# A change to a kernel

A Trainium2 kernel in raw Bass. Each change is traced through the code before it is run; then its result is given, and at the end why.

## The inputs

From the reference program:

~~~python
kernel_name = 'mk_vit_tower_cls_d1_tok_img768_r4_731d1c'
~~~

The reference program's inputs, by name, type and shape:

~~~text
x: float32 [32, 64, 64, 3]
cls_tok: float32 [1, 1, 192]
L0_tok_W0: float32 [192, 192]
L0_tok_b0: float32 [192]
L0_tok_W1: float32 [768, 192]
L0_tok_b1: float32 [192]
L0_tok_W2: float32 [3072, 192]
L0_tok_b2: float32 [192]
L0_attn_Wq: float32 [192, 512]
L0_attn_Wk: float32 [192, 512]
L0_attn_Wv: float32 [192, 768]
L0_attn_Wrk: float32 [32, 512]
L0_attn_r_w_bias: float32 [8, 64]
L0_attn_r_r_bias: float32 [8, 64]
L0_attn_Wo: float32 [768, 192]
L0_attn_bo: float32 [192]
L0_ffn_in_weight: float32 [768, 192]
L0_ffn_in_bias: float32 [768]
L0_ffn_out_weight: float32 [768, 192]
~~~

## The kernel

This version passes the check below. Parts that the changes do not touch are left out, as marked.

~~~python
from contextlib import ExitStack
import numpy as np
import concourse.bass as bass
from concourse import mybir
F32 = mybir.dt.float32
F32R = mybir.dt.float32r
ALU = mybir.AluOpType
ACT = mybir.ActivationFunctionType
AX = mybir.AxisListType
B, IMG, CH = 32, 64, 3
D = 192
H, KD, VD, RF = 8, 64, 96, 32
OC = H * VD // 128
HID = 768
PATCHES = (8, 16, 32)
GRIDS = tuple(IMG // p for p in PATCHES)
FIRST_TOKEN = (1, 1 + GRIDS[0] ** 2, 1 + GRIDS[0] ** 2 + GRIDS[1] ** 2)
T = FIRST_TOKEN[2] + GRIDS[2] ** 2
EPS = 1e-5
QSCALE = KD ** -0.5
KC = 2
DK = D // KC
G = 4
NQ = B // G
NT = G * T
TILE = 114
TILES = [(j * TILE, min(TILE, NT - j * TILE)) for j in range(-(-NT // TILE))]
HH = H // 2
HALVES = 2 * G
HT = HH * T
J = 4
RG = -(-T // J)
RWIN = 2 * T - 1
OQ = OC // 2 * 4
RBATCH = 4
RBATCHES = -(-RG // RBATCH)
HB = H * G
QM = H * KD // 128
MH = HID // 128
PIX = PATCHES[0] ** 2 * CH
SUB = (PATCHES[2] // PATCHES[0]) ** 2
NB = B * GRIDS[2] ** 2
KA, KB = 128, D - 128
WQ, WK, WV, WIN = 0, H * KD, 2 * H * KD, 2 * H * KD + H * VD
WCOLS = WIN + HID
RING = 4
PRE_ORDER = ([("xt", k) for k in range(KC)] + [("qk", m) for m in range(6)] + [("u", 0), ("u", 1)]
             + [("qk", m) for m in range(6, 2 * QM)] + [("rel", r) for r in range(RBATCHES)]
             + [("v", n) for n in range(2 * G)])
PRE_N = {use: n for n, use in enumerate(PRE_ORDER)}
PRE_USES = len(PRE_ORDER)
POST_WO, POST_XT, POST_UP, POST_DOWN = 0, 3, 5, 5 + MH
POST_USES = POST_DOWN + 3
LAG_SCORES, LAG_PROBS, LAG_VALUES = 1, 3, 4
PLAN = {
    (0, 0): [("v", 0), ("norm1", 0)],
    (0, 1): [("v", 1)],
    (0, 2): [("norm1", 1)],
    (1, 0): [("v", 2)],
    (1, 1): [("v", 3)],
    (1, 2): [("xt", 0)],
    (2, 0): [("qk", 0), ("qk", 1)],
    (2, 1): [("qk", 2), ("qk", 3)],
    (2, 2): [("qk", 4), ("qk", 5)],
    (3, 0): [("u", 0), ("u", 1)],
    (3, 1): [("qk", 6), ("qk", 7)],
    (3, 2): [("rel", 0), ("rel", 1)],
    (4, 0): [("wo", 0)],
    (4, 1): [("wo", 1)],
    (4, 2): [("wo", 2), ("norm2", 0)],
    (5, 0): [("rel", 2), ("rel", 3)],
    (5, 1): [("rel", 4), ("bias", 0), ("norm2", 1)],
    (5, 2): [("x2t", 0), ("rel", 5)],
    (6, 0): [("up", 0), ("up", 1)],
    (6, 1): [("up", 2), ("up", 3)],
    (6, 2): [("up", 4), ("up", 5)],
    (7, 0): [("down", 0)],
    (7, 1): [("down", 1)],
    (7, 2): [("down", 2)],
}
TAIL_WO = {0: 0, 2: 1}
OF_POST = ("wo", "norm2", "x2t", "up", "down")
assert PRE_USES % 2 == 0 and POST_USES % 2 == 0 and NB == 128
def positional_windows():
    nb = RF // 2
    rate = np.exp(np.log(T + 1) / nb).astype(np.float32)
    widths = rate ** np.arange(1, nb + 1, dtype=np.float32) - np.float32(1)
    pos = np.arange(RWIN)[None, :] - np.arange(J)[:, None] - (T - 1)
    inside = (widths[None, :, None] > np.abs(pos)[:, None, :]).astype(np.float32)
    signed = np.sign(pos)[:, None, :] * inside
    return np.concatenate([inside, signed], axis=1).reshape(J * RF, RWIN).astype(np.float32)
def build(nc, ins, out):
    with ExitStack() as ctx:
        def sb(name, shape, dtype=F32):
            return ctx.enter_context(nc.sbuf_tensor(name, shape, dtype))
        def psum(name):
            return ctx.enter_context(nc.psum_tensor(name, [128, 512], F32))
        def sem(name):
            return ctx.enter_context(nc.semaphore(name))
        b_tok = sb("b_tok", [128, 3, D])
# ... lines 101 to 104 left out
        w_rkt = sb("w_rkt", [128, HH, RF])
        rw_bias = sb("rw_bias", [128, QM])
        rr_bias = sb("rr_bias", [128, QM])
        r_diff = sb("r_diff", [128, QM])
# ... lines 109 to 114 left out
        u_bias = sb("u_bias", [J * RF, H])
# ... lines 116 to 120 left out
        v_sb = arena_v[:, :].rearrange("p (r i h v) -> p r i h v", r=2, i=G, h=H)
        w_tok2 = arena_v[0:DK, 0:KC * SUB * D].rearrange("p (k s d) -> p k s d", k=KC, s=SUB)
        arena_r = sb("arena_r", [128, 2 * HB * T])
        rel_sb = arena_r[:, :].rearrange("p (r n t) -> p r n t", r=2, n=HB)
        pix = arena_r[0:DK, 0:KC * SUB * NB].rearrange("p (k s n) -> p k s n", k=KC, s=SUB)
        k_sb = sb("k_sb", [128, 2, QM, NT])
        arena_k = k_sb[:, :, :, :].rearrange("p r m n -> p (r m n)")
        w_tok0 = arena_k[0:DK, 0:KC * D].rearrange("p (k d) -> p k d", k=KC)
        w_tok1 = arena_k[0:DK, KC * D:5 * KC * D].rearrange("p (k s d) -> p k s d", k=KC, s=4)
        TOK_TILES = SUB + 5
        arena_p = sb("arena_p", [128, 3 * RING * HT])
        tok_sb = arena_p[:, 0:TOK_TILES * D].rearrange("p (r d) -> p r d", r=TOK_TILES)
        hid = sb("hid", [128, MH, NT])
        h_in = sb("h_in", [128, 2, 3, D])
        h_bo = sb("h_bo", [128, 2, 3, D])
        ln1_stats = sb("ln1_stats", [128, 3, 6])
        ln1_mv = sb("ln1_mv", [128, 3, 2])
        ln1_rstd = sb("ln1_rstd", [128, 3])
        xn = sb("xn", [128, 3, D])
        x_hi = sb("x_hi", [128, NT], F32R)
# ... lines 141 to 161 left out
        x2_lo = sb("x2_lo", [128, NT], F32R)
        x2_b = sb("x2_b", [128, NT], F32R)
        y_sb = sb("y_sb", [128, 3, D])
        st_ps, s_ps, pt_ps, ot_ps = (psum(n) for n in ("st_ps", "s_ps", "pt_ps", "ot_ps"))
        pre_ps = [psum("pre_ps0"), psum("pre_ps1")]
        post_ps = [psum("post_ps0"), psum("post_ps1")]
        tok_ps = [pre_ps[0], pre_ps[1], post_ps[0], post_ps[1]]
        h_dram = nc.dram_tensor("h_scratch", (B, T, D), F32, kind="Internal").ap()
        h_rows = h_dram.rearrange("b t d -> (b t) d")
        out_rows = out.rearrange("b t d -> (b t) d")
        ld = {n: sem("ld_" + n) for n in (
            "w0", "pix", "w1", "w2", "btok", "qk", "v", "u", "rwb", "o", "in", "bin", "out", "const")}
        tok_mm = sem("tok_mm")
        tok_add = sem("tok_add")
        tok_wr = sem("tok_wr")
        cls_wr = sem("cls_wr")
        cleared = sem("cleared")
        w_split = sem("w_split")
        diff_done = sem("diff_done")
        x_hi_done = sem("x_hi_done")
        x2_hi_done = sem("x2_hi_done")
        u_mm = sem("u_mm")
        u_ready = sem("u_ready")
# ... lines 185 to 190 left out
        pre_full = [sem("pre_full0"), sem("pre_full1")]
        pre_evac = [sem("pre_evac0"), sem("pre_evac1")]
# ... lines 193 to 204 left out
        y_out = sem("y_out")
        block = ctx.enter_context(nc.Block())
        def wait(eng, s, value):
            if isinstance(value, int) and value <= 0:
                return
            eng.wait_ge(s, value)
        def pre_count(q, n):
            return q * (PRE_USES // 2) + (n // 2 + 1)
        def post_count(q, n):
            return q * (POST_USES // 2) + (n // 2 + 1)
        def lagged(q, par, slot, lag):
            if slot >= lag:
                return None if isinstance(q, int) and q == NQ else (q, par, slot - lag, q * HALVES + (slot - lag))
# ... lines 218 to 223 left out
        def ring(where):
            return where[2] % RING
        def dense(work, q, par, slot, part, pre, post):
            for kind, n in PLAN.get((slot, part), ()):
                if kind not in work:
# ... lines 229 to 246 left out
        def passes(eng, iteration, tail):
            iteration(0, 0, pre=True, post=False)
            with eng.Fori(1, NQ - 1, 2) as q:
                iteration(q, 1, pre=True, post=True)
                iteration(q + 1, 0, pre=True, post=True)
            iteration(NQ - 1, 1, pre=False, post=True)
            tail(NQ, 0)
        @block.sync
        def _(sp):
            def load_weights(name, c0, c1):
                sp.dma_start(w_a_raw[:, c0:c1], ins["w_a"][:, c0:c1]).then_inc(ld[name], 16)
                sp.dma_start(w_b_raw[:, c0:c1], ins["w_b"][:, c0:c1]).then_inc(ld[name], 16)
            for k in range(KC):
                sp.dma_start(w_tok0[:, k], ins["w0"][:, k]).then_inc(ld["w0"], 16)
                sp.dma_start(pix[:, k], ins["pix"][:, k]).then_inc(ld["pix"], 16)
            sp.dma_start(b_tok[:, :, :], ins["b_tok"]).then_inc(ld["btok"], 16)
            sp.dma_start(w_tok1, ins["w1"]).then_inc(ld["w1"], 16)
            for k in range(KC):
                sp.dma_start(w_tok2[:, k], ins["w2"][:, k]).then_inc(ld["w2"], 16)
            sp.dma_start(w_rkt[:, :, :], ins["w_rkt"]).then_inc(ld["u"], 16)
            sp.dma_start(rr_bias[:, :], ins["rr_bias"]).then_inc(ld["u"], 16)
            sp.dma_start(rw_bias[:, :], ins["rw_bias"]).then_inc(ld["rwb"], 16)
            sp.dma_start(ident[:, :], ins["ident"]).then_inc(ld["const"], 16)
            sp.dma_start(windows[:, :], ins["windows"]).then_inc(ld["const"], 16)
            sp.dma_start(b_o[:, :], ins["b_o"]).then_inc(ld["const"], 16)
            load_weights("qk", WQ, WV)
            load_weights("v", WV, WIN)
            sp.dma_start(w_o[:, :, :], ins["w_o"]).then_inc(ld["o"], 16)
            load_weights("in", WIN, WCOLS)
            sp.dma_start(b_in[:, :], ins["b_in"]).then_inc(ld["bin"], 16)
            sp.dma_start(w_out[:, :, :], ins["w_out"]).then_inc(ld["out"], 16)
            def load_quad(q, par):
                wait(sp, ln1_step, (q - 1) * 9)
                wait(sp, hbo_done, q - 1)
                for j, (t0, rows) in enumerate(TILES):
                    sp.dma_start(h_in[0:rows, par, j, :],
                                 h_rows[bass.ds(q * NT + t0, rows), :]).then_inc(h_ld[par], 16)
            def store_quad(q):
                for j, (t0, rows) in enumerate(TILES):
                    sp.wait_ge(post_evac[(POST_DOWN + j) % 2], post_count(q, POST_DOWN + j))
                    sp.dma_start(out_rows[bass.ds(q * NT + t0, rows), :],
                                 y_sb[0:rows, j, :]).then_inc(y_out, 16)
            sp.wait_ge(tok_wr, TOK_TILES * 2 * 16)
            sp.wait_ge(cls_wr, 16)
            sp.wait_ge(cleared, 1)
            load_quad(0, 0)
            load_quad(1, 1)
            load_quad(2, 0)
            with sp.Fori(1, NQ - 3, 1 + 1) as q:
                store_quad(q - 1)
                load_quad(q + 2, 1)
                store_quad(q)
                load_quad(q + 3, 0)
            for q in range(NQ - 3, NQ + 1):
                store_quad(q - 1)
                if q + 2 < NQ:
                    load_quad(q + 2, (q + 2) % 2)
            sp.wait_ge(y_out, NQ * 3 * 16)
        @block.gpsimd
        def _(pool):
            pool.dma_start(h_dram[:, 0, :], ins["cls"]).then_inc(cls_wr, 16)
            nc.gpsimd.memset(neg_half[:, :], -0.5)
            nc.gpsimd.memset(eps[:, :], EPS)
            for buf in (h_in, h_bo, ln1_mv, ln2_mv):
                nc.gpsimd.memset(buf[tuple(slice(None) for _ in buf.shape)], 0.0)
            nc.gpsimd.memset(h1[:, :, :], 0.0).then_inc(cleared, 1)
            nc.gpsimd.memset(zeros_bf[:, :], 0.0).then_inc(cleared, 1)
            nc.gpsimd.memset(u_diag[:, :, :, :, :], 0.0).then_inc(cleared, 1)
            step = 0
            for name, c0, c1 in (("qk", WQ, WV), ("v", WV, WIN), ("in", WIN, WCOLS)):
                pool.wait_ge(ld[name], 32)
                nc.gpsimd.tensor_copy(w_hi[:, c0:c1], w_a_raw[:, c0:c1]).then_inc(w_split, 1)
                nc.gpsimd.tensor_copy(w_bhi[:, c0:c1], w_b_raw[:, c0:c1]).then_inc(w_split, 1)
                pool.wait_ge(w_split, step + 1)
                nc.gpsimd.tensor_tensor(w_lo[:, c0:c1], w_a_raw[:, c0:c1], w_hi[:, c0:c1].bitcast(F32),
                                        ALU.subtract).then_inc(w_split, 1)
                pool.wait_ge(w_split, step + 2)
                nc.gpsimd.tensor_tensor(w_blo[:, c0:c1], w_b_raw[:, c0:c1], w_bhi[:, c0:c1].bitcast(F32),
                                        ALU.subtract).then_inc(w_split, 1)
                step += 4
            def bias(q, par, _):
                pool.wait_ge(h_ld[par], (q - par) * 24 + 48)
                wait(pool, post_evac[0], post_count(q - 2, POST_WO + 2))
                wait(pool, post_evac[1], post_count(q - 2, POST_WO + 1))
                nc.gpsimd.tensor_tensor(h_bo[:, par], h_in[:, par],
                                        b_o[:, :].unsqueeze(1).to_broadcast([128, 3, D]),
                                        ALU.add).then_inc(hbo_done, 1)
            def rstd(q, step, rstd_step, mv, out):
                pool.wait_ge(step, q * 9 + 6)
                nc.gpsimd.tensor_tensor(out[:, :], mv[:, :, 1], eps[:, :], ALU.add).then_inc(rstd_step, 1)
                pool.wait_ge(rstd_step, 2 * q + 1)
                nc.gpsimd.tensor_tensor(out[:, :], out[:, :], neg_half[:, :], ALU.pow).then_inc(rstd_step, 1)
            def normalize(where):
                if where is None:
                    return
                a, buf = where[3], ring(where)
                pool.wait_ge(recip_done, a + 1)
                wait(pool, pt_full, a - RING + 1)
                nc.gpsimd.tensor_tensor(probn[:, buf], prob[:, buf],
                                        precip[:, buf].unsqueeze(2).to_broadcast([T, HH, T]),
                                        ALU.mult).then_inc(probn_done, 1)
            work = {
                "norm1": lambda q, par, part: part or rstd(q, ln1_step, ln1_rstd_step, ln1_mv, ln1_rstd),
                "norm2": lambda q, par, part: part or rstd(q, ln2_step, ln2_rstd_step, ln2_mv, ln2_rstd),
                "bias": bias,
            }
            def iteration(q, par, pre, post):
                for slot in range(HALVES):
                    dense(work, q, par, slot, 0, pre, post)
                    dense(work, q, par, slot, 1, pre, post)
                    normalize(lagged(q, par, slot, LAG_SCORES))
                    dense(work, q, par, slot, 2, pre, post)
            def tail(q, par):
                normalize(lagged(q, par, 0, LAG_SCORES))
                work["norm2"](q - 1, 1 - par, 0)
            pool.wait_ge(ld["const"], 48)
            bias(0, 0, 0)
            work["norm1"](0, 0, 0)
            passes(pool, iteration, tail)
        @block.tensor
        def _(pe):
            def tok_tile(i, products):
                bank = tok_ps[i % 4]
                wait(pe, tok_add, i - 3)
                for n, (lhs, rhs) in enumerate(products):
                    last = nc.tensor.matmul(bank[:, 0:D], lhs, rhs, start=(n == 0),
                                            stop=(n == len(products) - 1))
                last.then_inc(tok_mm, 1)
            pe.wait_ge(ld["w0"], 32)
            pe.wait_ge(ld["pix"], 32)
            for s in range(SUB):
                tok_tile(s, [(pix[:, k, s, :], w_tok0[:, k, :]) for k in range(KC)])
            pe.wait_ge(ld["w1"], 16)
            for t in range(4):
                yb, xb = divmod(t, 2)
                tok_tile(SUB + t, [(pix[:, k, (2 * yb + ya) * 4 + 2 * xb + xa, :], w_tok1[:, k, 2 * ya + xa, :])
                                   for ya in range(2) for xa in range(2) for k in range(KC)])
            pe.wait_ge(ld["u"], 32)
            pe.wait_ge(diff_done, 1)
            for j in range(J):
                for h in range(H):
                    p = KD * (h % 2)
                    bank = (s_ps, pt_ps)[h % 2]
                    last = nc.tensor.matmul(bank[j * RF:(j + 1) * RF, h // 2:h // 2 + 1], w_rkt[p:p + KD, h // 2, :],
                                            r_diff[p:p + KD, h // 2:h // 2 + 1], start=True, stop=True)
            last.then_inc(u_mm, 1)
            pe.wait_ge(ld["w2"], 32)
            tok_tile(SUB + 4, [(pix[:, k, s, :], w_tok2[:, k, s, :]) for k in range(KC) for s in range(SUB)])
            def pre_use(q, n):
                wait(pe, pre_evac[n % 2], q * (PRE_USES // 2) + n // 2)
                return pre_ps[n % 2]
            def xt(q, par, _):
                pe.wait_ge(ln1_step, (q + 1) * 9)
                banks = [pre_use(q, PRE_N["xt", k]) for k in range(KC)]
                for k, (row, rows) in enumerate(((0, KA), (KA, KB))):
                    bank = banks[k]
                    for j, (t0, tokens) in enumerate(TILES):
                        last = nc.tensor.transpose(bank[0:rows, t0:t0 + tokens], xn[0:tokens, j, row:row + rows],
                                                   ident[0:tokens, 0:tokens])
                    last.then_inc(pre_full[PRE_N["xt", k] % 2], 1)
            def qk(q, par, m):
                n = PRE_N["qk", m]
                c = WQ + m * 128
                bank = pre_use(q, n)
                if m == 0:
                    for k in range(KC):
                        pe.wait_ge(pre_evac[PRE_N["xt", k] % 2], pre_count(q, PRE_N["xt", k]))
                passes_of = [(w_hi, x_hi), (w_hi, x_lo), (w_lo, x_hi), (w_bhi, x_b), (w_blo, x_b)]
                for i, (w, x) in enumerate(passes_of):
# ... lines 416 to 418 left out
            def v(q, par, img):
                tok = slice(img * T, (img + 1) * T)
                passes_of = [(x_hi, w_hi), (x_hi, w_lo), (x_lo, w_hi), (x_b, w_bhi), (x_b, w_blo)]
                for half in range(2):
                    n = PRE_N["v", 2 * img + half]
                    bank = pre_use(q, n)
                    c = WV + half * HH * VD
                    for i, (x, w) in enumerate(passes_of):
                        last = nc.tensor.matmul(bank[0:T, 0:HH * VD], x[:, tok], w[:, c:c + HH * VD],
                                                start=(i == 0), stop=(i == len(passes_of) - 1))
                    last.then_inc(pre_full[n % 2], 1)
# ... lines 430 to 507 left out
            def post_use(q, n):
                wait(pe, post_evac[n % 2], q * (POST_USES // 2) + n // 2)
                return post_ps[n % 2]
            def wo(q, par, j):
# ... lines 512 to 519 left out
                last.then_inc(post_full[n % 2], 1)
            def x2t(q, par, _):
                pe.wait_ge(ln2_step, (q + 1) * 9)
                banks = [post_use(q, POST_XT + k) for k in range(KC)]
                for k, (row, rows) in enumerate(((0, KA), (KA, KB))):
                    n = POST_XT + k
                    bank = banks[k]
                    for j, (t0, tokens) in enumerate(TILES):
                        last = nc.tensor.transpose(bank[0:rows, t0:t0 + tokens], x2[0:tokens, j, row:row + rows],
                                                   ident[0:tokens, 0:tokens])
                    last.then_inc(post_full[n % 2], 1)
            def up(q, par, m):
                n = POST_UP + m
                c = WIN + m * 128
                bank = post_use(q, n)
                if m == 0:
                    for k in range(KC):
                        pe.wait_ge(post_evac[(POST_XT + k) % 2], post_count(q, POST_XT + k))
                passes_of = [(w_hi, x2_hi), (w_hi, x2_lo), (w_lo, x2_hi), (w_bhi, x2_b), (w_blo, x2_b)]
                for i, (w, x) in enumerate(passes_of):
                    last = nc.tensor.matmul(bank[:, 0:NT], w[:, c:c + 128], x[:, :], start=(i == 0),
                                            stop=(i == len(passes_of) - 1))
                last.then_inc(post_full[n % 2], 1)
            def down(q, par, j):
                t0, rows = TILES[j]
                n = POST_DOWN + j
                bank = post_use(q, n)
                if j == 0:
                    for m in (MH - 2, MH - 1):
                        pe.wait_ge(post_evac[(POST_UP + m) % 2], post_count(q, POST_UP + m))
                for m in range(MH):
                    last = nc.tensor.matmul(bank[0:rows, 0:D], hid[:, m, t0:t0 + rows], w_out[:, m, :],
                                            start=(m == 0), stop=(m == MH - 1))
                last.then_inc(post_full[n % 2], 1)
            work = {"xt": xt, "qk": qk, "v": v, "u": u, "rel": rel, "wo": wo, "x2t": x2t, "up": up, "down": down}
            def iteration(q, par, pre, post):
                for slot in range(HALVES):
                    content(lagged(q, par, slot, 0))
                    dense(work, q, par, slot, 0, pre, post)
                    scores_transpose(lagged(q, par, slot, LAG_SCORES))
                    dense(work, q, par, slot, 1, pre, post)
                    probs_transpose(lagged(q, par, slot, LAG_PROBS))
                    dense(work, q, par, slot, 2, pre, post)
                    weighted_values(lagged(q, par, slot, LAG_VALUES))
            def tail(q, par):
# ... lines 565 to 576 left out
                for j in range(3):
                    down(q - 1, 1 - par, j)
            pe.wait_ge(ld["const"], 48)
            pe.wait_ge(cleared, 1)
            xt(0, 0, 0)
            pe.wait_ge(w_split, 4)
            pe.wait_ge(u_ready, 1)
            for kind, n in PRE_ORDER[KC:]:
                if kind != "v":
                    work[kind](0, 0, n)
            pe.wait_ge(w_split, 12)
            for name, count in (("o", 16), ("out", 16)):
                pe.wait_ge(ld[name], count)
            passes(pe, iteration, tail)
        @block.scalar
        def _(act):
            def xt(q, par, _):
                for k, (rows, dst) in enumerate(((KA, x_hi), (KB, x_b))):
                    n = PRE_N["xt", k]
                    act.wait_ge(pre_full[n % 2], pre_count(q, n))
                    nc.scalar.copy(dst[0:rows, :], pre_ps[n % 2][0:rows, 0:NT]).then_inc(x_hi_done, 1)
            def qk(q, par, m):
                if m >= QM:
                    return
                n = PRE_N["qk", m]
                act.wait_ge(pre_full[n % 2], pre_count(q, n))
                nc.scalar.activation(q_sb[:, par, m, :], pre_ps[n % 2][:, 0:NT], ACT.Identity,
                                     bias=rw_bias[:, m:m + 1], scale=QSCALE).then_inc(pre_evac[n % 2], 1)
            def v(q, par, img):
                n = PRE_N["v", 2 * img]
                act.wait_ge(pre_full[n % 2], pre_count(q, n))
                nc.scalar.copy(v_sb[0:T, par, img, 0:HH, :],
                               pre_ps[n % 2][0:T, 0:HH * VD]).then_inc(pre_evac[n % 2], 1)
            def rel(q, par, r):
                if r % 2:
                    return
                n = PRE_N["rel", r]
                act.wait_ge(pre_full[n % 2], pre_count(q, n))
                for o, i in rel_copies(par, r):
                    last = nc.scalar.copy(o, i)
                last.then_inc(pre_evac[n % 2], 1)
            def exponentials(where):
                if where is None:
                    return
                a = where[3]
                act.wait_ge(s_evac, a + 1)
                wait(act, probn_done, a - RING + 1)
                nc.scalar.activation(prob[:, ring(where)], shifted[:, a_parity(where)],
                                     ACT.Exp).then_inc(exp_done, 1)
            def probs_copy(where):
                if where is None:
                    return
                a, buf = where[3], ring(where)
                act.wait_ge(pt_full, a + 1)
                wait(act, ot_full, a - RING + 1)
                nc.scalar.copy(pt_sb[:, buf], pt_ps[0:T, 0:HT]).then_inc(pt_evac, 1)
            def outputs_copy(where):
# ... lines 634 to 641 left out
            def x2t(q, par, _):
                for k, (rows, dst) in enumerate(((KA, x2_hi), (KB, x2_b))):
                    n = POST_XT + k
                    act.wait_ge(post_full[n % 2], post_count(q, n))
                    nc.scalar.copy(dst[0:rows, :], post_ps[n % 2][0:rows, 0:NT]).then_inc(x2_hi_done, 1)
            def up(q, par, m):
                n = POST_UP + m
                act.wait_ge(post_full[n % 2], post_count(q, n))
                nc.scalar.activation(hid[:, m, :], post_ps[n % 2][:, 0:NT], ACT.Gelu,
                                     bias=b_in[:, m:m + 1]).then_inc(post_evac[n % 2], 1)
            work = {"xt": xt, "qk": qk, "v": v, "rel": rel, "x2t": x2t, "up": up}
            def iteration(q, par, pre, post):
                for slot in range(HALVES):
                    dense(work, q, par, slot, 0, pre, post)
                    exponentials(lagged(q, par, slot, LAG_SCORES))
                    dense(work, q, par, slot, 1, pre, post)
                    probs_copy(lagged(q, par, slot, LAG_PROBS))
                    dense(work, q, par, slot, 2, pre, post)
                    outputs_copy(lagged(q, par, slot, LAG_VALUES))
# ... lines 661 to 664 left out
                    if slot < LAG_PROBS:
                        probs_copy(lagged(q, par, slot, LAG_PROBS))
                    outputs_copy(lagged(q, par, slot, LAG_VALUES))
                x2t(q - 1, 1 - par, 0)
                for m in range(MH):
                    up(q - 1, 1 - par, m)
            for i in range(TOK_TILES):
                act.wait_ge(tok_add, i + 1)
                scale, first = (0, 0) if i < SUB else (1, SUB) if i < SUB + 4 else (2, SUB + 4)
                side = GRIDS[scale] // GRIDS[2]
                ys, xs = divmod(i - first, side)
                rows = h_dram[:, FIRST_TOKEN[scale]:FIRST_TOKEN[scale] + GRIDS[scale] ** 2, :]
                rows = rows.rearrange("b (Y y X x) d -> y x Y X b d", Y=2, X=2, y=side)[ys, xs]
                for Y in range(2):
                    act.dma_start(rows[Y], tok_sb[64 * Y:64 * Y + 64, i, :]).then_inc(tok_wr, 16)
            xt(0, 0, 0)
            act.wait_ge(ld["rwb"], 16)
            for kind, n in PRE_ORDER[KC:]:
                if kind in ("qk", "rel"):
                    work[kind](0, 0, n)
            act.wait_ge(ld["bin"], 16)
            passes(act, iteration, tail)
        @block.vector
        def _(dve):
            dve.wait_ge(ld["btok"], 16)
            for i in range(TOK_TILES):
                if i == SUB:
                    dve.wait_ge(ld["u"], 32)
                    dve.wait_ge(ld["rwb"], 16)
                    nc.vector.tensor_tensor(r_diff[:, :], rr_bias[:, :], rw_bias[:, :],
                                            ALU.subtract).then_inc(diff_done, 1)
                scale = 0 if i < SUB else 1 if i < SUB + 4 else 2
                dve.wait_ge(tok_mm, i + 1)
                nc.vector.tensor_tensor(tok_sb[:, i, :], tok_ps[i % 4][:, 0:D], b_tok[:, scale, :],
                                        ALU.add).then_inc(tok_add, 1)
            dve.wait_ge(u_mm, 1)
            for half, bank in enumerate((s_ps, pt_ps)):
                last = nc.vector.tensor_copy(u_bias[:, half::2], bank[:, 0:HH])
            last.then_inc(u_ready, 1)
            def aggregate(q, step, stats, mv):
                dve.wait_ge(step, q * 9 + 3)
                nc.vector.memset(spare[:, :], 0.0)
                for j, (_, rows) in enumerate(TILES):
                    nc.vector.bn_aggr(mv[0:rows, j, :], stats[0:rows, j, :]).then_inc(step, 1)
            def normalize(q, step, rstd_step, src, mv, rstd, dst):
                dve.wait_ge(rstd_step, 2 * (q + 1))
                for j, (_, rows) in enumerate(TILES):
                    nc.vector.tensor_scalar(dst[0:rows, j, :], src[0:rows, j, :], mv[0:rows, j, 0:1],
                                            rstd[0:rows, j:j + 1], ALU.subtract, ALU.mult).then_inc(step, 1)
            def norm1(q, par, part):
                if part == 0:
                    dve.wait_ge(h_ld[par], (q - par) * 24 + 48)
                    for j, (_, rows) in enumerate(TILES):
                        nc.vector.bn_stats(ln1_stats[0:rows, j, :], h_in[0:rows, par, j, :]).then_inc(ln1_step, 1)
                    aggregate(q, ln1_step, ln1_stats, ln1_mv)
                else:
                    normalize(q, ln1_step, ln1_rstd_step, h_in[:, par], ln1_mv, ln1_rstd, xn)
            def xt(q, par, _):
                for k, (src, dst) in enumerate(((x_hi, x_lo[:, :]), (x_b, x_b[KB:2 * KB, :]))):
                    n = PRE_N["xt", k]
                    rows = (KA, KB)[k]
                    dve.wait_ge(x_hi_done, 2 * q + (k + 1))
                    nc.vector.tensor_tensor(dst, pre_ps[n % 2][0:rows, 0:NT], src[0:rows, :].bitcast(F32),
                                            ALU.subtract).then_inc(pre_evac[n % 2], 1)
            def qk(q, par, m):
                if m < QM:
                    return
                n = PRE_N["qk", m]
                dve.wait_ge(pre_full[n % 2], pre_count(q, n))
                nc.vector.tensor_copy(k_sb[:, par, m - QM, :], pre_ps[n % 2][:, 0:NT]).then_inc(pre_evac[n % 2], 1)
            def v(q, par, img):
                n = PRE_N["v", 2 * img + 1]
                dve.wait_ge(pre_full[n % 2], pre_count(q, n))
                nc.vector.tensor_copy(v_sb[0:T, par, img, HH:H, :].rearrange("p h v -> p (h v)"),
                                      pre_ps[n % 2][0:T, 0:HH * VD]).then_inc(pre_evac[n % 2], 1)
            def u(q, par, half):
                n = PRE_N["u", half]
                dve.wait_ge(pre_full[n % 2], pre_count(q, n))
                for j in range(J):
                    count = len(range(j, T, J))
                    rows = slice(j * RF, (j + 1) * RF)
                    heads = slice(half, H, 2)
                    ps = pre_ps[n % 2][rows, 0:HH * G * RG].rearrange("p (h i g) -> p h i g", h=HH, i=G)
                    by_head = u_bias[rows, heads].unsqueeze(2).unsqueeze(3).to_broadcast([RF, HH, G, count])
                    last = nc.vector.tensor_tensor(u_diag[rows, j, heads, :, 0:count], ps[:, :, :, 0:count],
                                                   by_head, ALU.add)
                last.then_inc(pre_evac[n % 2], 1)
            def rel(q, par, r):
                if r % 2 == 0:
                    return
                n = PRE_N["rel", r]
                dve.wait_ge(pre_full[n % 2], pre_count(q, n))
                for o, i in rel_copies(par, r):
                    last = nc.vector.tensor_copy(o, i)
                last.then_inc(pre_evac[n % 2], 1)
            def scores_add(where):
                if where is None:
# ... lines 762 to 789 left out
            def wo(q, par, j):
# ... lines 791 to 795 left out
                nc.vector.tensor_tensor(h1[0:rows, j, :], post_ps[n % 2][0:rows, 0:D], h_bo[0:rows, par, j, :],
                                        ALU.add).then_inc(post_evac[n % 2], 1)
                dve.wait_ge(post_evac[n % 2], post_count(q, n))
                nc.vector.bn_stats(ln2_stats[0:rows, j, :], h1[0:rows, j, :]).then_inc(ln2_step, 1)
            def norm2(q, par, part):
                if part == 0:
                    aggregate(q, ln2_step, ln2_stats, ln2_mv)
                else:
                    normalize(q, ln2_step, ln2_rstd_step, h1, ln2_mv, ln2_rstd, x2)
            def x2t(q, par, _):
                for k, (src, dst) in enumerate(((x2_hi, x2_lo[:, :]), (x2_b, x2_b[KB:2 * KB, :]))):
                    n = POST_XT + k
                    rows = (KA, KB)[k]
                    dve.wait_ge(x2_hi_done, 2 * q + (k + 1))
                    nc.vector.tensor_tensor(dst, post_ps[n % 2][0:rows, 0:NT], src[0:rows, :].bitcast(F32),
                                            ALU.subtract).then_inc(post_evac[n % 2], 1)
            def down(q, par, j):
                rows = TILES[j][1]
                n = POST_DOWN + j
                if j == 0:
                    wait(dve, y_out, q * 48)
                dve.wait_ge(post_full[n % 2], post_count(q, n))
                nc.vector.tensor_tensor(y_sb[0:rows, j, :], post_ps[n % 2][0:rows, 0:D], h1[0:rows, j, :],
                                        ALU.add).then_inc(post_evac[n % 2], 1)
            work = {"norm1": norm1, "xt": xt, "qk": qk, "v": v, "u": u, "rel": rel, "wo": wo, "norm2": norm2,
                    "x2t": x2t, "down": down}
            def iteration(q, par, pre, post):
                for slot in range(HALVES):
                    scores_add(lagged(q, par, slot, 0))
                    dense(work, q, par, slot, 0, pre, post)
                    scores_shift(lagged(q, par, slot, LAG_SCORES))
                    dense(work, q, par, slot, 1, pre, post)
                    prob_sums(lagged(q, par, slot, LAG_SCORES))
                    dense(work, q, par, slot, 2, pre, post)
# ... lines 830 to 833 left out
                    wo(q - 1, 1 - par, j)
                norm2(q - 1, 1 - par, 0)
                norm2(q - 1, 1 - par, 1)
                x2t(q - 1, 1 - par, 0)
                for j in range(3):
                    down(q - 1, 1 - par, j)
            dve.wait_ge(cleared, 3)
            norm1(0, 0, 0)
            norm1(0, 0, 1)
            xt(0, 0, 0)
            for kind, n in PRE_ORDER[KC:]:
                if kind != "v":
                    work[kind](0, 0, n)
            passes(dve, iteration, tail)
def kernel(x, cls_tok, L0_tok_W0, L0_tok_b0, L0_tok_W1, L0_tok_b1, L0_tok_W2, L0_tok_b2, L0_attn_Wq, L0_attn_Wk,
# ... lines 849 to 853 left out
    p = PATCHES[0]
    def chunked(w):
        return a(w).reshape(KC, DK, -1).transpose(1, 0, 2)
    def patch_weight(w, side):
        w = a(w).reshape(side, p, side, p, CH, D).transpose(1, 3, 4, 0, 2, 5)
        return w.reshape(KC, DK, side * side, D).transpose(1, 0, 2, 3)
    pix = a(x).reshape(B, 2, 4, p, 2, 4, p, CH).transpose(3, 6, 7, 2, 5, 1, 4, 0)
    wide = np.concatenate([a(L0_attn_Wq), a(L0_attn_Wk), a(L0_attn_Wv), a(L0_ffn_in_weight).T], axis=1)
    b_tok = np.stack([a(L0_tok_b0), a(L0_tok_b1), a(L0_tok_b2)])
    arrays = {
        "pix": pix.reshape(KC, DK, SUB, NB).transpose(1, 0, 2, 3),
        "cls": np.broadcast_to(a(cls_tok)[0], (B, D)),
        "w0": chunked(L0_tok_W0),
        "w1": patch_weight(L0_tok_W1, 2),
        "w2": patch_weight(L0_tok_W2, 4),
        "b_tok": np.broadcast_to(b_tok[None], (128, 3, D)),
        "w_a": wide[0:KA],
        "w_b": np.concatenate([wide[KA:D], wide[KA:D]]),
# ... lines 872 to 882 left out
    feeds, ins = {}, {}
    for name, value in arrays.items():
        value = np.ascontiguousarray(value)
        feeds[f"in_{name}"] = value
        ins[name] = nc.dram_tensor(f"in_{name}", value.shape, mybir.dt.from_np(value.dtype), kind="ExternalInput").ap()
    out = nc.dram_tensor("out_h", (B, T, D), F32, kind="ExternalOutput").ap()
# ... lines 889 to 892 left out
~~~

## The check

Each version is built for the chip and then run in the instruction-level simulator with its race detector on. The run must end, and the outputs must be finite and agree with the reference within bounds. A version can fail by a data race, a semaphore race, a deadlock, NaN or inf, wrong values, a read of memory that it has not written, or a refusal by the build. The simulator fills memory that was never written with NaN and refuses most reads of bytes that still belong to an earlier tile.

## Change 1, to the kernel above

~~~diff
--- before.py
+++ after.py
@@ -40,6 +40,11 @@
 PIX = PATCHES[0] ** 2 * CH
 SUB = (PATCHES[2] // PATCHES[0]) ** 2
 NB = B * GRIDS[2] ** 2
+NB0 = G * GRIDS[2] ** 2
+TOK_TILES = ([("part", s) for s in range(8)] + [("mid", t) for t in range(4)] + [("large", 0)]
+             + [("first", i) for i in range(2)] + [("part", s) for s in range(8, SUB)])
+TOK_SIZE = {"part": 0, "first": 0, "mid": 1, "large": 2}
+FIRST_MID, LARGE = TOK_TILES.index(("mid", 0)), TOK_TILES.index(("large", 0))
 KA, KB = 128, D - 128
 WQ, WK, WV, WIN = 0, H * KD, 2 * H * KD, 2 * H * KD + H * VD
 WCOLS = WIN + HID
@@ -57,8 +62,7 @@
     (0, 1): [("v", 1)],
     (0, 2): [("norm1", 1)],
     (1, 0): [("v", 2)],
-    (1, 1): [("v", 3)],
-    (1, 2): [("xt", 0)],
+    (1, 1): [("v", 3), ("xt", 0)],
     (2, 0): [("qk", 0), ("qk", 1)],
     (2, 1): [("qk", 2), ("qk", 3)],
     (2, 2): [("qk", 4), ("qk", 5)],
@@ -68,9 +72,9 @@
     (4, 0): [("wo", 0)],
     (4, 1): [("wo", 1)],
     (4, 2): [("wo", 2), ("norm2", 0)],
-    (5, 0): [("rel", 2), ("rel", 3)],
-    (5, 1): [("rel", 4), ("bias", 0), ("norm2", 1)],
-    (5, 2): [("x2t", 0), ("rel", 5)],
+    (5, 0): [("rel", 2), ("rel", 3), ("norm2", 1)],
+    (5, 1): [("x2t", 0), ("rel", 4), ("bias", 0)],
+    (5, 2): [("rel", 5)],
     (6, 0): [("up", 0), ("up", 1)],
     (6, 1): [("up", 2), ("up", 3)],
     (6, 2): [("up", 4), ("up", 5)],
@@ -80,7 +84,7 @@
 }
 TAIL_WO = {0: 0, 2: 1}
 OF_POST = ("wo", "norm2", "x2t", "up", "down")
-assert PRE_USES % 2 == 0 and POST_USES % 2 == 0 and NB == 128
+assert PRE_USES % 2 == 0 and POST_USES % 2 == 0
 def positional_windows():
     nb = RF // 2
     rate = np.exp(np.log(T + 1) / nb).astype(np.float32)
@@ -127,10 +131,10 @@
         arena_k = k_sb[:, :, :, :].rearrange("p r m n -> p (r m n)")
         w_tok0 = arena_k[0:DK, 0:KC * D].rearrange("p (k d) -> p k d", k=KC)
         w_tok1 = arena_k[0:DK, KC * D:5 * KC * D].rearrange("p (k s d) -> p k s d", k=KC, s=4)
-        TOK_TILES = SUB + 5
-        arena_p = sb("arena_p", [128, 3 * RING * HT])
-        tok_sb = arena_p[:, 0:TOK_TILES * D].rearrange("p (r d) -> p r d", r=TOK_TILES)
+        arena_p = sb("arena_p", [128, max(3 * RING * HT, len(TOK_TILES) * D)])
+        tok_sb = arena_p[:, 0:len(TOK_TILES) * D].rearrange("p (r d) -> p r d", r=len(TOK_TILES))
         hid = sb("hid", [128, MH, NT])
+        pix_first = hid[0:DK, 0:2, 0:G * GRIDS[0] ** 2]
         h_in = sb("h_in", [128, 2, 3, D])
         h_bo = sb("h_bo", [128, 2, 3, D])
         ln1_stats = sb("ln1_stats", [128, 3, 6])
@@ -165,15 +169,17 @@
         st_ps, s_ps, pt_ps, ot_ps = (psum(n) for n in ("st_ps", "s_ps", "pt_ps", "ot_ps"))
         pre_ps = [psum("pre_ps0"), psum("pre_ps1")]
         post_ps = [psum("post_ps0"), psum("post_ps1")]
-        tok_ps = [pre_ps[0], pre_ps[1], post_ps[0], post_ps[1]]
+        tok_ps = [pre_ps[0], pre_ps[1], post_ps[0], post_ps[1], st_ps, s_ps, pt_ps, ot_ps]
         h_dram = nc.dram_tensor("h_scratch", (B, T, D), F32, kind="Internal").ap()
         h_rows = h_dram.rearrange("b t d -> (b t) d")
         out_rows = out.rearrange("b t d -> (b t) d")
         ld = {n: sem("ld_" + n) for n in (
-            "w0", "pix", "w1", "w2", "btok", "qk", "v", "u", "rwb", "o", "in", "bin", "out", "const")}
+            "w0", "pix", "first", "w1", "w2", "btok", "qk", "v", "u", "rwb", "o", "in", "bin", "out", "const")}
         tok_mm = sem("tok_mm")
         tok_add = sem("tok_add")
-        tok_wr = sem("tok_wr")
+        part_wr = sem("part_wr")
+        coarse_wr = sem("coarse_wr")
+        first_wr = sem("first_wr")
         cls_wr = sem("cls_wr")
         cleared = sem("cleared")
         w_split = sem("w_split")
@@ -208,6 +214,8 @@
             if isinstance(value, int) and value <= 0:
                 return
             eng.wait_ge(s, value)
+        def tok_rows(kind):
+            return NB - NB0 if kind == "part" else 128
         def pre_count(q, n):
             return q * (PRE_USES // 2) + (n // 2 + 1)
         def post_count(q, n):
@@ -263,6 +271,7 @@
             sp.dma_start(w_tok1, ins["w1"]).then_inc(ld["w1"], 16)
             for k in range(KC):
                 sp.dma_start(w_tok2[:, k], ins["w2"][:, k]).then_inc(ld["w2"], 16)
+            sp.dma_start(pix_first, ins["pix_first"]).then_inc(ld["first"], 16)
             sp.dma_start(w_rkt[:, :, :], ins["w_rkt"]).then_inc(ld["u"], 16)
             sp.dma_start(rr_bias[:, :], ins["rr_bias"]).then_inc(ld["u"], 16)
             sp.dma_start(rw_bias[:, :], ins["rw_bias"]).then_inc(ld["rwb"], 16)
@@ -286,10 +295,12 @@
                     sp.wait_ge(post_evac[(POST_DOWN + j) % 2], post_count(q, POST_DOWN + j))
                     sp.dma_start(out_rows[bass.ds(q * NT + t0, rows), :],
                                  y_sb[0:rows, j, :]).then_inc(y_out, 16)
-            sp.wait_ge(tok_wr, TOK_TILES * 2 * 16)
+            sp.wait_ge(coarse_wr, 5 * 4 * 16)
+            sp.wait_ge(first_wr, 2 * 16)
             sp.wait_ge(cls_wr, 16)
             sp.wait_ge(cleared, 1)
             load_quad(0, 0)
+            sp.wait_ge(part_wr, SUB * 2 * 16)
             load_quad(1, 1)
             load_quad(2, 0)
             with sp.Fori(1, NQ - 3, 1 + 1) as q:
@@ -365,33 +376,44 @@
             passes(pool, iteration, tail)
         @block.tensor
         def _(pe):
-            def tok_tile(i, products):
-                bank = tok_ps[i % 4]
-                wait(pe, tok_add, i - 3)
+            def bias_products():
+                pe.wait_ge(ld["u"], 32)
+                pe.wait_ge(diff_done, 1)
+                wait(pe, tok_add, 8)
+                for j in range(J):
+                    for h in range(H):
+                        p = KD * (h % 2)
+                        bank = (s_ps, pt_ps)[h % 2]
+                        last = nc.tensor.matmul(bank[j * RF:(j + 1) * RF, D + h // 2:D + h // 2 + 1],
+                                                w_rkt[p:p + KD, h // 2, :], r_diff[p:p + KD, h // 2:h // 2 + 1],
+                                                start=True, stop=True)
+                last.then_inc(u_mm, 1)
+            for i, (kind, t) in enumerate(TOK_TILES):
+                if i == 0:
+                    pe.wait_ge(ld["w0"], 32)
+                    pe.wait_ge(ld["pix"], 32)
+                if i == FIRST_MID:
+                    pe.wait_ge(ld["w1"], 16)
+                if i == LARGE:
+                    bias_products()
+                    pe.wait_ge(ld["w2"], 32)
+                if kind == "part":
+                    products = [(pix[:, k, t, NB0:NB], w_tok0[:, k, :]) for k in range(KC)]
+                elif kind == "first":
+                    if t == 0:
+                        pe.wait_ge(ld["first"], 16)
+                    products = [(pix_first[:, k, t * 128:(t + 1) * 128], w_tok0[:, k, :]) for k in range(KC)]
+                elif kind == "mid":
+                    yb, xb = divmod(t, 2)
+                    products = [(pix[:, k, (2 * yb + ya) * 4 + 2 * xb + xa, :], w_tok1[:, k, 2 * ya + xa, :])
+                                for ya in range(2) for xa in range(2) for k in range(KC)]
+                else:
+                    products = [(pix[:, k, s, :], w_tok2[:, k, s, :]) for k in range(KC) for s in range(SUB)]
+                wait(pe, tok_add, i - len(tok_ps) + 1)
                 for n, (lhs, rhs) in enumerate(products):
-                    last = nc.tensor.matmul(bank[:, 0:D], lhs, rhs, start=(n == 0),
+                    last = nc.tensor.matmul(tok_ps[i % 8][0:tok_rows(kind), 0:D], lhs, rhs, start=(n == 0),
                                             stop=(n == len(products) - 1))
                 last.then_inc(tok_mm, 1)
-            pe.wait_ge(ld["w0"], 32)
-            pe.wait_ge(ld["pix"], 32)
-            for s in range(SUB):
-                tok_tile(s, [(pix[:, k, s, :], w_tok0[:, k, :]) for k in range(KC)])
-            pe.wait_ge(ld["w1"], 16)
-            for t in range(4):
-                yb, xb = divmod(t, 2)
-                tok_tile(SUB + t, [(pix[:, k, (2 * yb + ya) * 4 + 2 * xb + xa, :], w_tok1[:, k, 2 * ya + xa, :])
-                                   for ya in range(2) for xa in range(2) for k in range(KC)])
-            pe.wait_ge(ld["u"], 32)
-            pe.wait_ge(diff_done, 1)
-            for j in range(J):
-                for h in range(H):
-                    p = KD * (h % 2)
-                    bank = (s_ps, pt_ps)[h % 2]
-                    last = nc.tensor.matmul(bank[j * RF:(j + 1) * RF, h // 2:h // 2 + 1], w_rkt[p:p + KD, h // 2, :],
-                                            r_diff[p:p + KD, h // 2:h // 2 + 1], start=True, stop=True)
-            last.then_inc(u_mm, 1)
-            pe.wait_ge(ld["w2"], 32)
-            tok_tile(SUB + 4, [(pix[:, k, s, :], w_tok2[:, k, s, :]) for k in range(KC) for s in range(SUB)])
             def pre_use(q, n):
                 wait(pe, pre_evac[n % 2], q * (PRE_USES // 2) + n // 2)
                 return pre_ps[n % 2]
@@ -533,6 +555,7 @@
                 c = WIN + m * 128
                 bank = post_use(q, n)
                 if m == 0:
+                    pe.wait_ge(w_split, 12)
                     for k in range(KC):
                         pe.wait_ge(post_evac[(POST_XT + k) % 2], post_count(q, POST_XT + k))
                 passes_of = [(w_hi, x2_hi), (w_hi, x2_lo), (w_lo, x2_hi), (w_bhi, x2_b), (w_blo, x2_b)]
@@ -584,7 +607,7 @@
             for kind, n in PRE_ORDER[KC:]:
                 if kind != "v":
                     work[kind](0, 0, n)
-            pe.wait_ge(w_split, 12)
+            pe.wait_ge(w_split, 8)
             for name, count in (("o", 16), ("out", 16)):
                 pe.wait_ge(ld[name], count)
             passes(pe, iteration, tail)
@@ -603,10 +626,11 @@
                 nc.scalar.activation(q_sb[:, par, m, :], pre_ps[n % 2][:, 0:NT], ACT.Identity,
                                      bias=rw_bias[:, m:m + 1], scale=QSCALE).then_inc(pre_evac[n % 2], 1)
             def v(q, par, img):
-                n = PRE_N["v", 2 * img]
-                act.wait_ge(pre_full[n % 2], pre_count(q, n))
-                nc.scalar.copy(v_sb[0:T, par, img, 0:HH, :],
-                               pre_ps[n % 2][0:T, 0:HH * VD]).then_inc(pre_evac[n % 2], 1)
+                for half in range(2):
+                    n = PRE_N["v", 2 * img + half]
+                    act.wait_ge(pre_full[n % 2], pre_count(q, n))
+                    nc.scalar.copy(v_sb[0:T, par, img, half * HH:(half + 1) * HH, :],
+                                   pre_ps[n % 2][0:T, 0:HH * VD]).then_inc(pre_evac[n % 2], 1)
             def rel(q, par, r):
                 if r % 2:
                     return
@@ -668,39 +692,44 @@
                 x2t(q - 1, 1 - par, 0)
                 for m in range(MH):
                     up(q - 1, 1 - par, m)
-            for i in range(TOK_TILES):
+            for i, (kind, t) in enumerate(TOK_TILES):
                 act.wait_ge(tok_add, i + 1)
-                scale, first = (0, 0) if i < SUB else (1, SUB) if i < SUB + 4 else (2, SUB + 4)
-                side = GRIDS[scale] // GRIDS[2]
-                ys, xs = divmod(i - first, side)
-                rows = h_dram[:, FIRST_TOKEN[scale]:FIRST_TOKEN[scale] + GRIDS[scale] ** 2, :]
-                rows = rows.rearrange("b (Y y X x) d -> y x Y X b d", Y=2, X=2, y=side)[ys, xs]
-                for Y in range(2):
-                    act.dma_start(rows[Y], tok_sb[64 * Y:64 * Y + 64, i, :]).then_inc(tok_wr, 16)
+                size = TOK_SIZE[kind]
+                if kind == "first":
+                    act.dma_start(h_dram[2 * t:2 * t + 2, FIRST_TOKEN[0]:FIRST_TOKEN[1], :],
+                                  tok_sb[:, i, :]).then_inc(first_wr, 16)
+                    continue
+                side = GRIDS[size] // GRIDS[2]
+                ys, xs = divmod(t, side)
+                row = 0
+                for b0, b1 in ((0, G), (G, B)):
+                    if kind == "part" and b0 == 0:
+                        continue
+                    rows = h_dram[b0:b1, FIRST_TOKEN[size]:FIRST_TOKEN[size] + GRIDS[size] ** 2, :]
+                    rows = rows.rearrange("b (Y y X x) d -> y x Y X b d", Y=2, X=2, y=side)[ys, xs]
+                    for Y in range(2):
+                        act.dma_start(rows[Y], tok_sb[row:row + 2 * (b1 - b0), i, :]).then_inc(
+                            part_wr if kind == "part" else coarse_wr, 16)
+                        row += 2 * (b1 - b0)
             xt(0, 0, 0)
             act.wait_ge(ld["rwb"], 16)
             for kind, n in PRE_ORDER[KC:]:
                 if kind in ("qk", "rel"):
                     work[kind](0, 0, n)
             act.wait_ge(ld["bin"], 16)
+            act.wait_ge(coarse_wr, 5 * 4 * 16)
+            act.wait_ge(first_wr, 2 * 16)
+            act.wait_ge(part_wr, SUB * 2 * 16)
             passes(act, iteration, tail)
         @block.vector
         def _(dve):
             dve.wait_ge(ld["btok"], 16)
-            for i in range(TOK_TILES):
-                if i == SUB:
-                    dve.wait_ge(ld["u"], 32)
-                    dve.wait_ge(ld["rwb"], 16)
-                    nc.vector.tensor_tensor(r_diff[:, :], rr_bias[:, :], rw_bias[:, :],
-                                            ALU.subtract).then_inc(diff_done, 1)
-                scale = 0 if i < SUB else 1 if i < SUB + 4 else 2
+            def add_bias(i):
                 dve.wait_ge(tok_mm, i + 1)
-                nc.vector.tensor_tensor(tok_sb[:, i, :], tok_ps[i % 4][:, 0:D], b_tok[:, scale, :],
-                                        ALU.add).then_inc(tok_add, 1)
-            dve.wait_ge(u_mm, 1)
-            for half, bank in enumerate((s_ps, pt_ps)):
-                last = nc.vector.tensor_copy(u_bias[:, half::2], bank[:, 0:HH])
-            last.then_inc(u_ready, 1)
+                kind = TOK_TILES[i][0]
+                rows = tok_rows(kind)
+                nc.vector.tensor_tensor(tok_sb[0:rows, i, :], tok_ps[i % 8][0:rows, 0:D],
+                                        b_tok[0:rows, TOK_SIZE[kind], :], ALU.add).then_inc(tok_add, 1)
             def aggregate(q, step, stats, mv):
                 dve.wait_ge(step, q * 9 + 3)
                 nc.vector.memset(spare[:, :], 0.0)
@@ -732,11 +761,6 @@
                 n = PRE_N["qk", m]
                 dve.wait_ge(pre_full[n % 2], pre_count(q, n))
                 nc.vector.tensor_copy(k_sb[:, par, m - QM, :], pre_ps[n % 2][:, 0:NT]).then_inc(pre_evac[n % 2], 1)
-            def v(q, par, img):
-                n = PRE_N["v", 2 * img + 1]
-                dve.wait_ge(pre_full[n % 2], pre_count(q, n))
-                nc.vector.tensor_copy(v_sb[0:T, par, img, HH:H, :].rearrange("p h v -> p (h v)"),
-                                      pre_ps[n % 2][0:T, 0:HH * VD]).then_inc(pre_evac[n % 2], 1)
             def u(q, par, half):
                 n = PRE_N["u", half]
                 dve.wait_ge(pre_full[n % 2], pre_count(q, n))
@@ -817,7 +841,7 @@
                 dve.wait_ge(post_full[n % 2], post_count(q, n))
                 nc.vector.tensor_tensor(y_sb[0:rows, j, :], post_ps[n % 2][0:rows, 0:D], h1[0:rows, j, :],
                                         ALU.add).then_inc(post_evac[n % 2], 1)
-            work = {"norm1": norm1, "xt": xt, "qk": qk, "v": v, "u": u, "rel": rel, "wo": wo, "norm2": norm2,
+            work = {"norm1": norm1, "xt": xt, "qk": qk, "u": u, "rel": rel, "wo": wo, "norm2": norm2,
                     "x2t": x2t, "down": down}
             def iteration(q, par, pre, post):
                 for slot in range(HALVES):
@@ -837,6 +861,18 @@
                 x2t(q - 1, 1 - par, 0)
                 for j in range(3):
                     down(q - 1, 1 - par, j)
+            for i in range(len(TOK_TILES)):
+                if i == FIRST_MID:
+                    dve.wait_ge(ld["u"], 32)
+                    dve.wait_ge(ld["rwb"], 16)
+                    nc.vector.tensor_tensor(r_diff[:, :], rr_bias[:, :], rw_bias[:, :],
+                                            ALU.subtract).then_inc(diff_done, 1)
+                if i == LARGE + 1:
+                    dve.wait_ge(u_mm, 1)
+                    for half, bank in enumerate((s_ps, pt_ps)):
+                        last = nc.vector.tensor_copy(u_bias[:, half::2], bank[:, D:D + HH])
+                    last.then_inc(u_ready, 1)
+                add_bias(i)
             dve.wait_ge(cleared, 3)
             norm1(0, 0, 0)
             norm1(0, 0, 1)
@@ -857,11 +893,14 @@
     def patch_weight(w, side):
         w = a(w).reshape(side, p, side, p, CH, D).transpose(1, 3, 4, 0, 2, 5)
         return w.reshape(KC, DK, side * side, D).transpose(1, 0, 2, 3)
-    pix = a(x).reshape(B, 2, 4, p, 2, 4, p, CH).transpose(3, 6, 7, 2, 5, 1, 4, 0)
+    pix = a(x).reshape(B, 2, 4, p, 2, 4, p, CH).transpose(3, 6, 7, 2, 5, 1, 4, 0).reshape(PIX, SUB, 4, B)
+    pix = np.concatenate([pix[..., :G].reshape(PIX, SUB, NB0), pix[..., G:].reshape(PIX, SUB, NB - NB0)], axis=2)
+    pix_first = a(x)[:G].reshape(G, GRIDS[0], p, GRIDS[0], p, CH).transpose(2, 4, 5, 0, 1, 3)
     wide = np.concatenate([a(L0_attn_Wq), a(L0_attn_Wk), a(L0_attn_Wv), a(L0_ffn_in_weight).T], axis=1)
     b_tok = np.stack([a(L0_tok_b0), a(L0_tok_b1), a(L0_tok_b2)])
     arrays = {
         "pix": pix.reshape(KC, DK, SUB, NB).transpose(1, 0, 2, 3),
+        "pix_first": pix_first.reshape(KC, DK, G * GRIDS[0] ** 2).transpose(1, 0, 2),
         "cls": np.broadcast_to(a(cls_tok)[0], (B, D)),
         "w0": chunked(L0_tok_W0),
         "w1": patch_weight(L0_tok_W1, 2),
~~~

### Trace

1. The diff in order.
- Constants: `NB0 = G * GRIDS[2] ** 2` = 16; `TOK_TILES` becomes a list of 8 part, 4 mid, 1 large, 2 first, 8 part = 23 entries; FIRST_MID = 8, LARGE = 12.
- PLAN: `xt` moves to (1, 1), `norm2` 1 to (5, 0), `x2t` to the front of (5, 1).
- `arena_p` gets a max; `tok_sb` has 23 rows; `pix_first` aliases `hid`.
- `tok_ps` covers all eight banks; `tok_wr` splits into `part_wr`, `coarse_wr`, `first_wr`; `ld["first"]` is new.
- sync: load of `pix_first`, new waits before `load_quad`.
- tensor: rewritten token loop, `bias_products` at columns D.., `w_split` wait split into 8 and 12.
- scalar: `v` evacuates both halves; stores rewritten; three waits before `passes`.
- vector: token loop moved after the definitions; `v` removed.
- host: `pix` reordered, `pix_first` added.

2. Shapes. GRIDS = 8, 4, 2; T = 1+64+16+4 = 85; NT = 340; HT = 340. `pix` columns are (Y X b) per batch group: 0..15 for images 0..3, 16..127 for the other 28. Part uses 112 columns, `[0:112, 0:D]`. `pix_first` is 4*64 = 256 columns, two tiles of 128, inside `hid[0:96, 0:2, 0:256]`, with NT = 340 wide. Host: (2,4,5,0,1,3) gives (p, p, CH, G, gy, gx); reshape (2, 96, 256), transpose (96, 2, 256). This matches the feature order (p, p, CH) of `pix`.

3. Host `pix`: the old transpose gives (p, p, CH, y, x, Y, X, b): axes 3,6,7,2,5,1,4,0. Reshaped (192, 16, 4, 32); sliced `[..., :4]` to 16 and `4:` to 112, concatenated to 128. NB = 128. Good.

4. Stores. For mid, group 0: row 0, Y=0 takes `tok_sb[0:8]` = (X=2, b=4); Y=1 takes 8:16; then 16:72 and 72:128. Part starts row 0 with 112 rows: 0:56, 56:112. Its tile rows hold columns 16..127, so row 0 is right. The first tile: 128 rows are images 2t, 2t+1, with 64 tokens row-major, destination `h_dram[2t:2t+2, 1:65, :]` of shape (2, 64, 192) against source (128, 192). The old store had destination (X, b, d) = (2, 32, 192) from (64, 192), so differing shapes with equal counts were used before. `rows[Y]` stays 3-D for both groups. Token order b, y, x is row-major, and part index s = y*4+x with Y outer gives token (Y*4+y)*8 + X*4+x, the same row-major grid.

5. Counts: coarse 5 tiles * 4 stores * 16 = 320, matching `5 * 4 * 16`. First: 2 * 16. Part: 16 * 2 * 16 = 512, matching `SUB * 2 * 16`. All DMAs of each semaphore are awaited in full, so partial sums do not matter.

6. Is quad 0 covered by coarse, first and cls? Images 0..3 rows: cls, first, mid group 0, large group 0. Yes. Quads 1 and 2 wait for parts, and `load_quad(1, 1)` follows that wait. `wait(sp, ln1_step, (q-1)*9)` is 0 for q = 1 and 9 for q = 2, placed after `part_wr`.

7. Deadlock at startup? ACT issues stores for tiles in order and waits `tok_add` up to 23 before `xt(0,0,0)`. DVE's 23 adds depend on `tok_mm`, PE on `tok_add`. PE tile i waits `tok_add >= i-7`. At i = 8 `tok_add >= 1`; DVE at i = 8 first needs ld u and rwb, then diff. PE `bias_products` before tile 12 waits `diff_done` (DVE issues it after eight adds, which need tiles 0..7) and `tok_add >= 8`. DVE at i = 13 waits `u_mm`, already issued before tile 12. No cycle. PE waits `ld["w2"]`, `first`; SP issues those loads without waits ahead.

8. Banks with `tok_ps[i % 8]`: tile 12 uses bank 4 (st_ps), 13 s_ps, 14 pt_ps. `bias_products` writes s_ps and pt_ps, columns D+0..3 = 192..195, just before tile 12. Who holds s_ps then? Tile 5 (added by `tok_add` 6) and pt_ps tile 6 (7), both covered by `tok_add >= 8`. DVE reads `bank[:, D:D+HH]` at i == LARGE+1 = 13, before `add_bias(13)`. But PE tile 13's wait on `tok_add` is only for 6, already met, so does PE write s_ps[:, 0:192] while DVE reads s_ps[:, 192:196]? PE order: bias matmuls, tile 12 (32 matmuls), tile 13 into s_ps, tile 14 into pt_ps. The only PE waits before tile 13 are `ld["first"]` and `tok_add >= 13 - 8 + 1 = 6`. Neither depends on the DVE copies of `u_bias`.

9. Timing of that pair. DVE reaches the copies after `add_bias(12)`, which waits `tok_mm >= 13`, the end of tile 12. At that moment PE goes straight to tile 13, two matmuls into s_ps, all 128 partitions. DVE's copies of s_ps then pt_ps begin at the same time as tile 13's and 14's matmuls. The Trainium skill's PSUM page states that two engines on the same bank and quadrant at once raise `PSUM_COLLISION`, disjoint columns included, and that guarding is by bank and quadrant. The copies read all 128 partitions, so the quadrants coincide. No semaphore orders `copy(s_ps)` against tile 13's write in either direction.

10. Could the wait on `tok_add` be higher? i = 13, `len(tok_ps)` = 8: value 6. Tile 14: 7. Tile 15 on bank 7: 8. `u_ready` is waited only later, `pe.wait_ge(u_ready, 1)` after `xt(0, 0, 0)`. So the pair stays open. Values are a separate matter: tile 13 with `start=True` clears only the bits, not the data, of the bank, so columns 192..195 keep their numbers. The byte ranges are disjoint: 0:192 against 192:196. The exposure is the bank conflict, which the check names under a data race when unordered accesses share a bank.

11. Other accesses of that kind: bias matmuls against DVE reads of s_ps/pt_ps by tiles 5 and 6 are closed by `tok_add >= 8`. Tile i on bank i%8 against the add of tile i-8: closed by i-7. Later use of the four attention banks is behind `xt` in `pre_use`; PE waits `ln1_step >= 9` first, which DVE makes after all adds. `xt` into pre_ps0 is closed that way too.

12. Aliases. `pix_first` in `hid`: first write of `hid` is `up` in q = 1's pass, far after. `tok_sb`: 23*192 = 4416 columns; 3*4*340 = 4080, so `arena_p` grows by 336*4 = 1344 bytes. The total cannot be formed with lines left out. `prob` and others in `arena_p` are written after ACT's three waits before `passes`; POOL's writes there follow ACT's exponentials; the buffers that the left-out `scores_add`/`scores_shift` write are not printed. `k_sb` overlays `w_tok0`/`w_tok1`, and `rel_sb` overlays `pix`: PE's token matmuls precede the `pre_full` increments that gate those writes. `v_sb` over `w_tok2` is likewise behind PE.

13. `v` moved wholly to ACT: `pre_evac` increments stay one per use; n and n+1 alternate parity, ACT evacuates both in order. `v_sb[..., half*HH:(half+1)*HH, :]` has 4-D shape [85, 4, 96] against [85, 384]; the old ACT copy had the same pair. Consumers wait on `pre_evac` counts in left-out `weighted_values`.

14. PLAN: ACT runs `xt` after `exponentials` in part 1, and PE issues (1,1) v 3 then xt; `norm1` 1 at (0, 2) precedes. `x2t` at (5, 1) after `norm2` 1 at (5, 0); POOL runs `norm2` 0 at (4, 2). Post uses keep order wo, xt, up. `bias` in (5, 1) still waits its own semaphores.

15. `w_split` 8 covers the qk and v weights; `up` waits 12 at m = 0. The count of POOL increments is 12. No fault.

16. Weighing: the clearest open pair is DVE's `tensor_copy(u_bias[:, half::2], bank[:, D:D + HH])` against tiles 13 and 14 in the same banks, with PE not waiting for it. It is met on every schedule, since DVE and PE are both released by tile 12's end. Nothing suggests wrong values or a hang first. The remaining doubt is whether the detector works at bank or byte level; the check lists bank conflicts among races. The forecast is a data race on s_ps/pt_ps.

Verdict before the run: it fails with a data race (chance of passing: 18 in 100).

### Result

The version failed with a data race.

~~~text
PsumBankConflict: PSUM bank conflict (core 0): DVE READ(s_ps) and the earlier PE WRITE(s_ps) both use PSUM bank 1, partitions 0-31, and nothing orders them: the earlier instruction is PE instruction #114 and engine DVE is only synchronized with PE instructions through #112.
Prior Instruction I-655 :  PE Matmult out=[dt.float32@s_ps_set:[[512, 128], [1, 192]]] in=[dt.float32@k_sb_set+192:[[2720, 96], [1, 192]], dt.float32@hid_set+340:[[2040, 96], [1, 128]]] start_tensor_calc=False stop_tensor_calc=True tile_size=(128, 128) tile_position=(0, 0)  update:S[tok_mm]++1
Current Instruction I-3681 : DVE TensorCopy wait:S[u_mm]>=1 out=[dt.float32@u_bias_set:[[8, 128], [2, 4]]] in=[dt.float32@s_ps_set+192:[[512, 128], [1, 4]]] 
~~~

## Trying a fix

Steps 8 to 10 found this fault. The message's DVE TensorCopy at s_ps+192 is the `u_bias` copy, and its PE Matmult, instruction #114, is the second matmul of tile 13; DVE follows PE only through #112, the end of tile 12. A repair must hold tile 13 until `u_ready`.

~~~diff
--- before.py
+++ after.py
@@ -398,4 +398,6 @@
                     bias_products()
                     pe.wait_ge(ld["w2"], 32)
+                if i == LARGE + 1:
+                    pe.wait_ge(u_ready, 1)
                 if kind == "part":
                     products = [(pix[:, k, t, NB0:NB], w_tok0[:, k, :]) for k in range(KC)]
~~~

`u_ready` rises with the second copy, the one from `pt_ps`, so one wait before tile 13 also covers tile 14. No cycle arises: the copies need only `u_mm` and the add of tile 12, both fed by earlier PE work. The semaphore still gets one increment, and the later wait for 1 remains true. The doubt left is a second fault hidden behind this one, such as an arena alias in left-out lines. Chance of passing: 86 in 100.

The patched version passed the check.

The pass confirms that one wait before tile 13 suffices for both copies; the patched version was not run on a chip. It cures the fault, giving up the overlap of tile 13's matmuls with tile 12's add and the copies. "A repair must hold tile 13 until `u_ready`" is too strict: giving tiles 13 and 14 banks other than `s_ps` and `pt_ps` removes the conflict too. The later wait for `u_ready` is now redundant.

## Why change 1 failed

The rule that decides the case is in the Trainium skill's PSUM page: order engines by bank and quadrant, not by address. Before the change `tok_ps` held only the `pre_ps` and `post_ps` banks, so no token tile wrote the banks that the `u_bias` copies read. On a chip an overlap in time would raise `PSUM_COLLISION` even at disjoint columns; whether these two overlap in a given run is not known.

The trace in hindsight. The forecast before the first run was right. Step 8 decided it, with step 10 recounting the waits. Step 9 is false in "begin at the same time as tile 13's and 14's matmuls": DVE first performs the add of tile 12, and the message lists tile 13's write as the earlier access. Step 16 is false in "met on every schedule, since DVE and PE are both released by tile 12's end": tile 13 also waits for `ld["first"]`; the missing order holds on every schedule, an overlap in time need not. For the same reason step 9's "At that moment PE goes straight to tile 13" is not certain.

The result settles step 16's doubt: for two engines in PSUM the detector works on bank and partitions, not bytes. Steps 10 and 16 are also false in saying that the check names bank conflicts among races: its text lists a data race and does not mention banks. Step 13 calls the three-dimensional `[85, 4, 96]` 4-D, which changes nothing.

The `pt_ps` half with tile 14 is not named by the message. Steps 12 and 13 rested partly on left-out consumers; the patched version's pass showed no fault there.

To carry over. When a ring of PSUM banks is enlarged to take in banks that hold another result, check that the ring's next writer of each such bank waits for the reader of that result wherever the two touch the same 32-partition quadrant, since separate columns do not separate two engines there.
